# Macaron block: two routed expert layers around top-32 attention

A Trainium2 kernel in raw Bass, and a series of changes to it. Each change is traced through the code, then its result is given.

The kernel holds 32 tiles of 128 tokens in `xres` and works in 8 steps of 4 tiles: an expert layer, attention over the 32 best keys, then a second expert layer. For each step GPSIMD scatters two rows per token to `xs` by indirect DMA; SP loads blocks of 128 rows, TensorE, ScalarE and VectorE run the expert, and GPSIMD stores each block's results to `yt` by a second indirect DMA. VectorE joins the results to `xres` with their gates. `Weave` mixes the block work (`slot`) into each engine's step work through `turn()`. Ordering between engines is by explicit semaphores, with starting credits given by SP, and GPSIMD waits on its own semaphores (`ids`, `rg_done`, `idx_cp`) before it uses what it wrote.

## The inputs

The reference program's inputs, by name, type and shape:

~~~text
L0_attn_x: float32 [8, 512, 128]
L0_attn_Wq: float32 [128, 128]
L0_attn_bq: float32 [128]
L0_attn_Wk: float32 [128, 128]
L0_attn_bk: float32 [128]
L0_attn_Wv: float32 [128, 128]
L0_attn_bv: float32 [128]
L0_attn_gamma: float32 [128]
L0_attn_beta: float32 [128]
L0_ffn_ln_gamma: float32 [128]
L0_ffn_ln_beta: float32 [128]
L0_ffn_router_w: float32 [8, 128]
L0_ffn_gate_up_w: float32 [8, 768, 128]
L0_ffn_down_w: float32 [8, 128, 384]
L0_ffn_shared_gate_up_w: float32 [256, 128]
L0_ffn_shared_down_w: float32 [128, 128]
~~~

## The kernel

This version passes the check below. Parts that the changes do not touch are left out, as marked.

~~~python
import itertools
from collections import namedtuple
from contextlib import ExitStack
import concourse.bass as bass
from concourse import mybir
F32 = mybir.dt.float32
BF16 = mybir.dt.bfloat16
I32 = mybir.dt.int32
ALU = mybir.AluOpType
ACT = mybir.ActivationFunctionType
AX_X = mybir.AxisListType.X
P = 128
D = 128
NT = 32
TB = 4
STEPS = 8
GROUPS = ((3, 3, 2), (7, 1))
LISTS = ((2, 3, 6, 8), (3, 5, 6, 7, 8))
NG = sum(len(g) for g in GROUPS)
FIRST_CHAINS = (0, 1, 2, 3, 5, 8)
LATE = (3,)
EMPTY_AT = ()
RING, XRING = STEPS, 4
NE = 8
FF = 384
FC = FF // P
XW = D + 1
RESULTS = 2 * NT * P
YB = 12
EPS = 1e-5
SCALE = 128 ** -0.5
SLOPE = 0.01
TAKEN = -3.0e38
TAKEN_BELOW = -2.9e38
RSQRT_SEED = float(0x5F3759DF)
KTOP = 32
NSTEP = 3
def sums(counts):
    return tuple(itertools.accumulate(counts, initial=0))
SPARE = NE - 1
Phase = namedtuple("Phase", "layer group steps at lo hi blocks first last")
def phases():
    group = 0
    for layer in range(2):
        for lo, end in itertools.pairwise(sums(GROUPS[layer])):
            listed, at = 0, lo
            for to in (n for n in LISTS[layer] if lo < n <= end):
# ... lines 48 to 52 left out
PHASE = tuple(phases())
PHASES = len(PHASE)
FLUSHES = sums(p.last for p in PHASE)
FIRST = sums(p.blocks for p in PHASE)
STEPS_OF = tuple(p.steps for p in PHASE if p.last)
REGION = tuple(TB * n * P + P for n in STEPS_OF)
ROWS = tuple(NE * r + SPARE * P for r in REGION)
ROW0 = sums(ROWS)
GROUP_ROWS = -(-ROW0[-1] // NG)
MOST_B = max(p.blocks for p in PHASE)
Turn = namedtuple("Turn", "a A J p mixed searched routed")
def turns():
    searched = [[None] * EMPTY_AT.count(s) + [s] for s in range(STEPS)]
    a = [None, None, *itertools.chain(*searched), None, None]
    of = [(a[n], a[n - 1], a[n - 2], None if n + 1 == len(a) or a[n + 1] in LATE else a[n + 1]) for n in range(2, len(a))]
    for n, t in enumerate(of):
        yield Turn(*t, *(sum(u[k] is not None for u in of[:n + 1]) for k in (1, 0, 2)))
TURNS = tuple(turns())
ALONE = (0,) + LATE
LAST_G = STEPS_OF[-1]
RUNS = (0, FIRST[len(LISTS[0])], FIRST[-1])
WEAVE = {
# ... lines 75 to 92 left out
VALUES, AFTER, AFTER_LATE, PICKS, SHARED, SHARED_LATE = 9, 13, 12, 19, 26, 31
def block_parts(ahead=True):
    for e in range(NE):
        yield e, 4
    for lo, hi in itertools.pairwise(RUNS):
        down = lo
        if ahead:
# ... lines 100 to 115 left out
class Weave:
    def __init__(self, name, kinds, make, ahead=True):
        counts = [[0] * int(w[1:]) if w[0] == "z" else [int(w)] for w in WEAVE[name].split()]
        self.counts = itertools.chain(*counts)
        self.parts = (p for p in block_parts(ahead) if p[1] in kinds)
        self.make = make
    def __call__(self):
        for _ in range(next(self.counts)):
            self.make(*next(self.parts))
    def rest(self):
        assert next(self.counts, None) is None
        for p in self.parts:
            self.make(*p)
def macaron(nc, x, wq, bq, wk, bk, wv, bv, ga, ba, gf, bf, rw, guw, dnw, sguw, sdnw, out, xs, yt):
    ctx = ExitStack()
    with ctx:
        def sb(name, shape, dt=F32):
            return ctx.enter_context(nc.sbuf_tensor(name, shape, dt))
        def sem(name):
            return ctx.enter_context(nc.semaphore(name))
        def bank(name):
            return ctx.enter_context(nc.psum_tensor(name, [P, TB, P], F32))
# ... lines 138 to 143 left out
        ps_pf = w1[:, 1, 0:(TB + 1) * NE].rearrange("p (t e) -> p t e", e=NE)
        def ff(t):
            return t[:, 0:FC, :].rearrange("p c f -> p (c f)")
        ident = sb("ident", [P, P])
        upper = sb("upper", [P, P], BF16)
        ones = sb("ones", [P, P], BF16)
        one_f = sb("one_f", [P, P])
        first_w = sb("first_w", [P, NE])
        region0 = sb("region0", [P, NG, NE])
        blk_no = sb("blk_no", [P, MOST_B])
        blk_row = sb("blk_row", [P, MOST_B])
        result_no = sb("result_no", [P, NT, 2], I32)
        pads = sb("pads", [P, NE + SPARE, XW])
        ga_b, ba_b, bv_b = (sb(n, [P, D]) for n in ("ga_b", "ba_b", "bv_b"))
        bq_c, bk_c, gf_c, bf_c = (sb(n, [P, 1]) for n in ("bq_c", "bk_c", "gf_c", "bf_c"))
        raw_gu = sb("raw_gu", [P, NE, 2 * FC, D])
        raw_dn = sb("raw_dn", [P, NE, FF])
        raw_sm = sb("raw_sm", [P, 6, P])
        raw_rw = sb("raw_rw", [NE, D])
        gu_t = sb("gu_t", [P, NE, 2 * FF])
        dn_t = sb("dn_t", [P, NE, FF])
        sm_t = sb("sm_t", [P, 6, P])
        rw_t = sb("rw_t", [P, NE])
        sg_t, su_t, sd_t, wq_t, wk_t, wv_t = (sm_t[:, n, :] for n in range(6))
        xres = sb("xres", [P, NT, D])
        lg_all = sb("lg_all", [P, NT, NE])
        oh_all = sb("oh_all", [P, 2, NT, NE])
        m1_all = sb("m1_all", [P, NT])
        gates = sb("gates", [P, 2, NT])
        run = sb("run", [P, NE])
        bn6 = sb("bn6", [P, NT, 6])
        mv = sb("mv", [P, NT, 2])
        var_e = sb("var_e", [P, NT])
        rstd = sb("rstd", [P, NT])
        nw_t = sb("nw_t", [P, NT])
        nmr = sb("nmr", [P, NT])
        zz = [sb(f"zz{n}", [P, TB, 2, XW]) for n in range(RING)]
        nz_t = sb("nz_t", [P, TB, P])
        sel = sb("sel", [P, 2 * TB + 1, NE], BF16)
        pos = sb("pos", [P, TB, NE])
        r8 = sb("r8", [P, TB, NE])
        r8b = sb("r8b", [P, TB, NE])
        r16 = sb("r16", [P, 2, TB, NE])
        f4 = sb("f4", [P, TB])
        s_idx = [sb(f"s_idx{n}", [P, 2, TB], I32) for n in range(RING)]
        sg = sb("sg", [P, TB * P])
        sh = sb("sh", [P, TB, P])
        yg = [sb(f"yg{n}", [P, TB, 2, D]) for n in range(2)]
        raw_gu_row = raw_gu[:].rearrange("p e c d -> p (e c d)")
        ends_of_yg = sums([TB * 2 * D] * LAST_G)
        yg_last = [raw_gu_row[:, lo:lo + TB * 2 * D].rearrange("p (t c d) -> p t c d", c=2, d=D) for lo in ends_of_yg[:-1]]
        blocks_at = sums([ends_of_yg[-1], 4 * FF, YB * D])[1:]
        h_t = raw_gu_row[:, blocks_at[0]:blocks_at[1]].rearrange("p (k f) -> p k f", k=4)
        yb = raw_gu_row[:, blocks_at[1]:blocks_at[2]].rearrange("p (k d) -> p k d", k=YB)
        xn = [sb(f"xn{n}", [P, TB, D]) for n in range(XRING)]
        xn_t = sb("xn_t", [P, TB, P])
        q_t = sb("q_t", [P, TB, P])
        k_t = sb("k_t", [P, TB, P])
        v = sb("v", [P, TB, D])
        sc = sb("sc", [P, TB, P])
        top = sb("top", [P, TB, KTOP])
        wk_s = sb("wk_s", [P, TB, P])
        nmax = sb("nmax", [P, TB])
        ex = sb("ex", [P, TB, P])
        pr = sb("pr", [P, TB, P])
        psum_p = sb("psum_p", [P, TB])
        rinv = sb("rinv", [P, TB])
        pr_t = sb("pr_t", [P, TB, P])
        o = sb("o", [P, TB, D])
        rr = sb("rr", [P, TB, D])
        rn = sb("rn", [P, TB, D])
        gt = sb("gt", [P, NT, NE])
        g4 = sb("g4", [P, 6, NT])
        cnt = sb("cnt", [P, NE], I32)
        full = sb("full", [P, NE], I32)
        nbk = sb("nbk", [P, NE])
        more = sb("more", [P, NE])
        skip = sb("skip", [P, NE])
        skip_of = sb("skip_of", [P, NE])
        lead = sb("lead", [P, 1])
        listed = sb("listed", [P, NE + 1])
        bend = sb("bend", [P, NE])
        upto = sb("upto", [P, NE + 1])
        cmpb = sb("cmpb", [P, MOST_B, NE])
        cmpb2 = sb("cmpb2", [P, MOST_B, NE])
        be = sb("be", [P, MOST_B])
        bs = sb("bs", [P, MOST_B])
        tab_w = sb("tab_w", [P, FIRST[-1]], I32)
        tab_r = sb("tab_r", [P, FIRST[-1]], I32)
        ends = sb("ends", [P, NG * NE], I32)
        xin = sb("xin", [P, 4, XW])
        idx = sb("idx", [P, YB], I32)
        ws = raw_dn[:].rearrange("p (k e) f -> p k (e f)", k=4)
        x_t = sb("x_t", [P, 2, P])
        sil = sb("sil", [P, 3, FF])
        ld_f, ld_c, ld_sm, ld_qkv, ld_dn = (sem(n) for n in ("ld_f", "ld_c", "ld_sm", "ld_qkv", "ld_dn"))
        ld_gu = [sem(f"ld_gu{n}") for n in range(2)]
        ld_x = [sem(f"ld_x{n}") for n in range(len(FIRST_CHAINS) - 1)]
        cst, pc, pad_z = sem("cst"), sem("pc"), sem("pad_z")
        wt_ps, wt_a, wt_v, wq_ps, wq_v = (sem(n) for n in ("wt_ps", "wt_a", "wt_v", "wq_ps", "wq_v"))
        bn1, ag1, bn2, ag2, bn3, ag3, nw, nw2, nd = (sem(n) for n in ("bn1", "ag1", "bn2", "ag2", "bn3", "ag3", "nw", "nw2", "nd"))
        z_done, ids = sem("z_done"), sem("ids")
        nzT_ps, nzT_sb, lg_ps, lg_sb = (sem(n) for n in ("nzT_ps", "nzT_sb", "lg_ps", "lg_sb"))
        shG, shU, sg_done, shh, shD, xr_done = (sem(n) for n in ("shG", "shU", "sg_done", "shh", "shD", "xr_done"))
        rc, sel_done, pf_ps = (sem(n) for n in ("rc", "sel_done", "pf_ps"))
        scat = [sem(f"scat{n}") for n in range(RING)]
        tl, tl_e, bl, ended, tab, gts, run0, padded = (
            sem(n) for n in ("tl", "tl_e", "bl", "ended", "tab", "gts", "run0", "padded"))
        cb = sem("cb")
        yld = [sem(f"yld{n}") for n in range(2)]
        yld_last = [[sem(f"yld_last{n}_{h}") for h in range(2)] for n in range(LAST_G)]
        xn_done, xnT_ps, xnT_sb, q_ps, q_sb, k_ps, k_sb, v_ps, v_sb = (
            sem(n) for n in ("xn_done", "xnT_ps", "xnT_sb", "q_ps", "q_sb", "k_ps", "k_sb", "v_ps", "v_sb"))
        s_ps, sc_sb, tk, nm_done, ex_done, pr_done, ri_done, prT_ps, prT_sb, o_ps = (
            sem(n) for n in ("s_ps", "sc_sb", "tk", "nm_done", "ex_done", "pr_done", "ri_done", "prT_ps", "prT_sb", "o_ps"))
        o_sb = sem("o_sb")
        lr_done, rr_done, rn_done, rg_done, x2_done = (sem(n) for n in ("lr_done", "rr_done", "rn_done", "rg_done", "x2_done"))
        out_st, spare = sem("out_st"), sem("spare")
        passed = {e: sem(f"passed_{n}") for e, n in (
            (nc.vector.engine, "dve"), (nc.gpsimd.engine, "pool"), (nc.sync.engine, "sp"))}
        xin_ld = [sem(f"xin_ld{k}") for k in range(4)]
        ws_ld = [sem(f"ws_ld{k}") for k in range(4)]
        yst = [sem(f"yst{k}") for k in range(YB)]
        xT_ps, xT_sb, g_ps, u_ps, sil_done, h_done, y_ps, y_sb, idx_cp = (
            sem(n) for n in ("xT_ps", "xT_sb", "g_ps", "u_ps", "sil_done", "h_done", "y_ps", "y_sb", "idx_cp"))
        CREDITS = [(xT_ps, 4), (idx_cp, 4), (xT_sb, 3), (g_ps, 5), (u_ps, 4), (sil_done, 4), (h_done, 5),
                   (y_ps, 8), (y_sb, 6), (shh, 1), (xr_done, 1), (prT_sb, 1), (pr_done, TB), (ex_done, TB),
                   (nm_done, 1), (o_ps, 1), (o_sb, 1), (v_sb, 1), (x2_done, 1), (rn_done, TB), (cb, 2 * 2 * TB)]
        ctx.enter_context(nc.allow_low_precision(reason="rows' numbers are whole and below 2**24, exact in float32"))
        block = ctx.enter_context(nc.Block())
        N_NW = 3 + 3 * NSTEP
        FIRST_NORMS = len(FIRST_CHAINS) - 1
        ROUTE_AT, AFTER_AT = TB, 2 * TB
        N_PICK = 11
        N_ROWS = 4
        N_RC = N_PICK + N_ROWS
        N_TOP = 2 * TB * (KTOP // 8)
        N_SCAT = 2 * TB * 16
        N_CB = 2 * TB
        def apart(eng):
            eng.sem_inc(passed[eng.engine], 1)
        chain_alone, chain_at, rows_before = {}, {}, {}
        c, n_x, n_z = FIRST_NORMS, 0, STEPS
        def alone(p):
            nonlocal c, n_x
            rows_before[c], chain_alone[p] = (n_x, n_z), c
            c, n_x = c + 1, n_x + 1
        for s, f in enumerate(TURNS):
            if f.a in ALONE:
                alone(f.a)
            if f.p is not None or f.J is not None:
                rows_before[c], chain_at[s] = (n_x, n_z), c
                c, n_x, n_z = c + 1, n_x + (f.p is not None), n_z + (f.J is not None)
        ps_us = (ps_u, ps_h)
        def stored_by(B, k):
            return 16 * len(range(k, B, YB))
        def last_results(eng, n, h):
            tile, k = (PHASE[-1].lo + n) * TB, h * (TB // 2)
            rows = yt[2 * P * (tile + k):2 * P * (tile + k + TB // 2)].rearrange("(t p c) d -> p t c d", p=P, c=2)
            eng.dma_start(yg_last[n][:, k:k + TB // 2], rows).then_inc(yld_last[n][h], 16)
        def last_output(eng, n, h):
            tile = (PHASE[-1].lo + n) * TB + h * (TB // 2)
            eng.wait_ge(cb, (STEPS + PHASE[-1].lo + n) * N_CB + 2 * N_CB + (h + 1) * TB)
            eng.dma_start(out[tile:tile + TB // 2].rearrange("t p d -> p t d"), xres[:, tile:tile + TB // 2, :]).then_inc(out_st, 16)
        @block.sync
        def _(sp):
            for s, n in CREDITS:
                sp.sem_inc(s, n)
            def tokens(lo, hi, s):
                sp.dma_start(xres[:, lo:hi, :], x[lo:hi].rearrange("t p d -> p t d")).then_inc(s, 16)
            chains = list(itertools.pairwise(FIRST_CHAINS))
            for n, (lo, hi) in enumerate(chains[:3]):
                tokens(lo * TB, hi * TB, ld_x[n])
            sp.wait_ge(ld_sm, 16 * 3)
            half = NE // 2
            sp.dma_start(raw_gu[:, 0:half], guw[0:half].rearrange("e (c p) d -> p e c d", p=P)).then_inc(ld_gu[0], 16)
            sp.dma_start(raw_dn[:], dnw.rearrange("e p f -> p e f")).then_inc(ld_dn, 16)
            for n, (lo, hi) in enumerate(chains[3:], 3):
                tokens(lo * TB, hi * TB, ld_x[n])
                if n == 3:
                    sp.dma_start(raw_gu[:, half:], guw[half:].rearrange("e (c p) d -> p e c d", p=P)).then_inc(ld_gu[1], 16)
            def fill_spare(g):
                at = ROW0[g] + NE * REGION[g]
                sp.dma_start(xs[at:at + SPARE * P].rearrange("(s p) d -> p s d", p=P), pads[:, NE:, :]).then_inc(spare, 16)
                turn()
            rows, offs = {}, {}
            def several(table, at, n, most):
                _, r = nc.values_load_multi_w_load_instructions(table[0:1, bass.ds(at, n)], [mybir.EngineType.SP], min_val=0, max_val=most,
                                                                skip_runtime_bounds_check_because="the tables are made on the chip from counts within these bounds")
                return r
            def bisect(B):
                return sum(B >= f for f in FIRST) - 1
            def begin(ph):
                sp.wait_ge(tab, ph + 1)
                apart(sp)
                if PHASE[ph].last:
                    sp.wait_ge(padded, FLUSHES[ph + 1] * (16 * NE))
                    apart(sp)
                    sp.wait_ge(spare, 16 * (PHASE[ph].group + 1))
                    apart(sp)
                for J in range(PHASE[ph].at, PHASE[ph].hi):
                    R = PHASE[ph].layer * STEPS + J
                    sp.wait_ge(scat[R % RING], (R // RING + 1) * N_SCAT)
                    apart(sp)
            def read(B, table, regs, most):
                many = min(4, FIRST[bisect(B) + 1] - B)
                regs.update(enumerate(several(table, B, many, most), B))
            def slot(B, part):
                k = B % 4
                ph = bisect(B)
                if part == 0:
                    if B == 0:
                        sp.wait_ge(wt_a, 1 + 2 * NE)
# ... lines 357 to 362 left out
                else:
# ... lines 364 to 367 left out
                    if (B - FIRST[ph]) % 4 == 2 and B + 2 < FIRST[ph + 1]:
                        read(B + 2, tab_r, rows, ROW0[-1] - P)
                        read(B + 2, tab_w, offs, (NE - 1) * FF)
            turn = Weave("sp", (0, 1), slot, ahead=False)
            def fill_all(g):
                sp.wait_ge(ended, g + 1)
# ... lines 374 to 379 left out
            def stored(ph):
                for B in range(FIRST[ph + 1], FIRST[ph + 1] + YB):
                    sp.wait_ge(yst[B % YB], stored_by(FIRST[ph + 1], B % YB))
                    apart(sp)
            def results_of(tile):
                return yt[2 * P * tile:2 * P * (tile + TB)].rearrange("(t p c) d -> p t c d", p=P, c=2)
            def results(C, n, tile):
                sp.wait_ge(cb, C * N_CB + N_CB)
                apart(sp)
                sp.dma_start(yg[n][:], results_of(tile)).then_inc(yld[n], 16)
                turn()
            def output(C, tile):
                sp.wait_ge(cb, C * N_CB + 3 * N_CB)
                sp.dma_start(out[tile:tile + TB].rearrange("t p d -> p t d"), xres[:, tile:tile + TB, :]).then_inc(out_st, 16)
                turn()
            sp.wait_ge(pad_z, 1)
# ... lines 396 to 412 left out
            F = PHASE[-1].lo
# ... lines 414 to 418 left out
            for n in range(LAST_G):
                last_output(sp, n, 0)
            sp.wait_ge(out_st, 16 * (STEPS + LAST_G))
            for k in range(YB):
                sp.wait_ge(yst[k], stored_by(FIRST[-1], k))
        @block.tensor
        def _(pe):
# ... lines 426 to 432 left out
            def attention_weights():
                pe.wait_ge(ld_qkv, 16 * 3)
                pe.wait_ge(shh, STEPS + 1)
                prefixes_read(STEPS)
                for n in range(3):
                    t = pe.transpose(w1[:, n, :], raw_sm[:, 3 + n, :], ident[:])
                t.then_inc(wq_ps, 1)
            def prefixes_read(done):
                if done:
                    pe.wait_ge(rc, (done - 1) * N_RC + (N_PICK + 2))
# ... lines 443 to 450 left out
            def mix(A):
                pe.wait_ge(prT_sb, A + 2)
                pe.wait_ge(v_sb, A + 2)
                for k in range(TB):
                    t = pe.matmul(w1[:, k, :], pr_t[:, k, :], v[:, k, :], start=True, stop=True)
                t.then_inc(o_ps, 1)
            def turn_x(n, scored, done):
# ... lines 458 to 473 left out
            def queries(p):
                pe.wait_ge(wq_v, 1)
                pe.wait_ge(xnT_sb, p + 1)
                pe.matmul(w0[:], wq_t, xn_t[:], start=True, stop=True).then_inc(q_ps, 1)
            def keys(p, R, done):
                pe.wait_ge(v_sb, p + 1)
# ... lines 480 to 482 left out
                else:
                    prefixes_read(done)
                pe.matmul(w1[:], wk_t, xn_t[:], start=True, stop=True).then_inc(k_ps, 1)
            def logits(R):
                pe.wait_ge(nzT_sb, R + 1)
                for k in range(TB):
                    t = pe.matmul(ps_lg[:, k, :], nz_t[:, k, :], rw_t[:], start=True, stop=True)
                t.then_inc(lg_ps, 1)
            def values(a, done):
                pe.wait_ge(k_sb, a + 1)
                pe.wait_ge(o_sb, a + 1)
                prefixes_read(done)
                for k in range(TB):
                    t = pe.matmul(w1[:, k, :], xn_t[:, k, :], wv_t, start=True, stop=True)
                t.then_inc(v_ps, 1)
            def scores(a, done):
                pe.wait_ge(q_sb, a + 1)
                pe.wait_ge(k_sb, a + 1)
                pe.wait_ge(xr_done, done + 1)
                for k in range(TB):
                    t = pe.matmul(w0[:, k, :], q_t[:, k, :], k_t[:, k, :], start=True, stop=True)
                t.then_inc(s_ps, 1)
            def shared_up(R, a, p):
# ... lines 506 to 513 left out
                if a is None and p is None:
                    prefixes_read(R)
                pe.matmul(w0[:], sg_t, nz_t[:], start=True, stop=True).then_inc(shG, 1)
                pe.matmul(w1[:], su_t, nz_t[:], start=True, stop=True).then_inc(shU, 1)
            def prefixes(R, listed):
                pe.wait_ge(sel_done, R + 1)
                pe.wait_ge(shh, R + 2)
                pe.wait_ge(lg_sb, listed)
                pe.matmul(ps_pf, upper[:], sel[:, TB:, :], start=True, stop=False)
                for n in range(1, TB + 1):
                    t = pe.matmul(ps_pf, ones[:], sel[:, TB - n:2 * TB + 1 - n, :], start=False, stop=(n == TB))
                t.then_inc(pf_ps, 1)
            def shared_down(R):
                pe.wait_ge(shh, R + 2)
                for k in range(TB):
                    t = pe.matmul(w0[:, k, :], sh[:, k, :], sd_t, start=True, stop=True)
                t.then_inc(shD, 1)
            def expert(e):
# ... lines 532 to 546 left out
            def weights(B):
                return pe.value_load(tab_w[0:1, bass.ds(B, 1)], min_val=0, max_val=(NE - 1) * FF)
            def slot(B, part):
# ... lines 550 to 559 left out
                elif part == 1:
# ... lines 561 to 563 left out
                    for c in range(FC):
                        t = pe.matmul(ps_g[k][:, c, :], ws[:, k4, c * P:(c + 1) * P], x_t[:, k, :], start=True, stop=True)
                    t.then_inc(g_ps, 1)
                elif part == 2:
                    pe.wait_ge(h_done, B + 4)
                    for c in range(FC):
                        t = pe.matmul(ps_us[k][:, c, :], ws[:, k4, FF + c * P:FF + (c + 1) * P], x_t[:, k, :], start=True, stop=True)
                    t.then_inc(u_ps, 1)
                    held[B] = weights(B)
# ... lines 573 to 598 left out
            for f in TURNS:
# ... lines 600 to 602 left out
                R = None if J is None else STEPS + J
# ... lines 604 to 647 left out
        def _(act):
# ... lines 649 to 662 left out
            def expert(e):
                for n, to in ((0, gu_t[:, e, 0:FF]), (2, dn_t[:, e, :])):
                    use = 3 * e + n
                    act.wait_ge(wt_ps, 2 + use)
                    act.copy(to, ff(weight_banks[use % len(weight_banks)])).then_inc(wt_a, 1)
# ... lines 668 to 684 left out
            def first_rows(R):
                norm_z(R, R * TB, R * TB, max(n for n in range(FIRST_NORMS) if FIRST_CHAINS[n] <= R))
            def turn_p(A):
                act.wait_ge(prT_ps, A + 1)
                act.copy(pr_t[:], w1[:]).then_inc(prT_sb, 1)
# ... lines 690 to 697 left out
            def turn_x(a):
                act.wait_ge(xnT_ps, a + 1)
                act.copy(xn_t[:], w0[:]).then_inc(xnT_sb, 1)
            def turn_z(R):
                act.wait_ge(nzT_ps, R + 1)
                act.activation(nz_t[:], w1[:], ACT.Identity, bias=bf_c[:], scale=gf_c[:]).then_inc(nzT_sb, 1)
            def queries(a):
                act.wait_ge(q_ps, a + 1)
                act.activation(q_t[:], w0[:], ACT.Identity, bias=bq_c[:]).then_inc(q_sb, 1)
            def keys(a):
                act.wait_ge(k_ps, a + 1)
                act.activation(k_t[:], w1[:], ACT.Identity, bias=bk_c[:]).then_inc(k_sb, 1)
            def logits(R, tile):
                act.wait_ge(lg_ps, R + 1)
                act.copy(lg_all[:, bass.ds(tile, TB), :], ps_lg).then_inc(lg_sb, 1)
            def scores(a):
                act.wait_ge(s_ps, a + 1)
                act.wait_ge(nm_done, a + 1)
                act.wait_ge(ex_done, (a + 1) * TB)
                act.copy(sc[:], w0[:]).then_inc(sc_sb, 1)
            def norm_r(A):
                act.wait_ge(nw2, A * (N_NW + 1) + (N_NW + 1))
                act.wait_ge(x2_done, A + 1)
                for k in range(TB):
                    act.activation(rn[:, k, :], rr[:, k, :], ACT.Identity,
                                   bias=nmr[:, AFTER_AT + k:AFTER_AT + k + 1], scale=rstd[:, AFTER_AT + k:AFTER_AT + k + 1]).then_inc(rn_done, 1)
                    turn()
            def shared(R):
                act.wait_ge(shG, R + 1)
                act.wait_ge(shh, R + 1)
                act.activation(sg[:], w0[:].rearrange("p t d -> p (t d)"), ACT.Silu).then_inc(sg_done, 1)
            def exps(a):
                act.wait_ge(nm_done, a + 2)
                act.wait_ge(pr_done, (a + 1) * TB)
                for k in range(TB):
                    act.activation(ex[:, k, :], sc[:, k, :], ACT.Exp, bias=nmax[:, k:k + 1], scale=SCALE).then_inc(ex_done, 1)
                    turn()
            def gates_of_layer(n):
                for k, count in ((0, 1), (1, 7)):
                    act.wait_ge(tl, n * 9 + count)
                    t, s = ((gt[:], gt[:]), (g4[:, 4, :], g4[:, 3, :]))[k]
                    act.activation(t, s, ACT.Exp).then_inc(tl_e, 1)
                    turn()
# ... lines 741 to 832 left out
        def _(dve):
            dve.memset(pads[:, :, 0:D], 0.0).then_inc(pad_z, 1)
            def expert(e):
                use = 3 * e + 1
                dve.wait_ge(wt_ps, 2 + use)
                dve.tensor_copy(gu_t[:, e, FF:2 * FF], ff(weight_banks[use % len(weight_banks)])).then_inc(wt_v, 1)
            def row(t):
                return t.rearrange("p t d -> p (t d)")
            def res(tile, k):
                return row(xres[:, bass.ds(tile + k, 1), :])
            def links(chain, at):
                n = [0]
                def link(ins, by=1):
                    n[0] += by
                    ins.then_inc(chain, by)
                    dve.wait_ge(chain, at + n[0])
                return link, n
# ... lines 850 to 857 left out
            def stats_before(a, tile):
                dve.wait_ge(cb, a * N_CB + 3 * N_CB)
                apart(dve)
                stats(lambda k: res(tile, k), 0, bn1, ag1, a * TB, turn)
            def stats_after(A):
                dve.wait_ge(rr_done, A + 1)
                apart(dve)
                stats(lambda k: rr[:, k, :], AFTER_AT, bn2, ag2, A * TB, turn)
            def stats_route(R, A, tile):
                dve.wait_ge(x2_done, A + 2)
                apart(dve)
                stats(lambda k: res(tile, k), ROUTE_AT, bn3, ag3, R * TB, turn)
            N_NORM = 2 + 3 * NSTEP
            def newton(n, chain, at, lo, mid, hi):
# ... lines 872 to 883 left out
                if n == 1:
                    u = dve.tensor_scalar(y.bitcast(I32), w.bitcast(I32), -0.5, RSQRT_SEED, ALU.mult, ALU.add)
                elif n % 3 == 2:
                    u = dve.scalar_tensor_tensor(t, y, -0.5, y, ALU.mult, ALU.mult)
# ... lines 888 to 894 left out
            def centre(lo, hi, done):
                dve.scalar_tensor_tensor(nmr[:, lo:hi], mv[:, lo:hi, 0], -1.0, rstd[:, lo:hi], ALU.mult, ALU.mult).then_inc(done, 1)
            def norms_after(n, A):
                if n == 0:
                    dve.wait_ge(ag2, A * TB + TB)
                if n < N_NORM:
                    newton(n, nw2, A * (N_NW + 1), AFTER_AT, AFTER_AT + TB, AFTER_AT + TB)
                else:
                    centre(AFTER_AT, AFTER_AT + TB, nw2)
            def first_stats(R):
                if R in FIRST_CHAINS:
                    dve.wait_ge(ld_x[FIRST_CHAINS.index(R)], 16)
                stats(lambda k: res(R * TB, k), R * TB, bn3, ag3, R * TB, turn)
            def first_norms(J, lo, hi):
                dve.wait_ge(ag3, hi)
                for m in range(N_NORM):
                    newton(m, nw, J * N_NW, lo, lo, hi)
                    turn()
                centre(lo, hi, nd)
                turn()
            def bc(t):
                return t.rearrange("p (t o) -> p t o", o=1).broadcast_to([P, TB, NE])
            def tokens(t):
                return t.rearrange("p (o e) -> p o e", o=1).broadcast_to([P, TB, NE])
# ... lines 919 to 951 left out
            def shared(R):
                dve.wait_ge(shU, R + 1)
                dve.wait_ge(sg_done, R + 1)
                dve.tensor_tensor(sh[:].rearrange("p t d -> p (t d)"), sg[:], w1[:].rearrange("p t d -> p (t d)"),
                                  ALU.mult).then_inc(shh, 1)
                turn()
# ... lines 958 to 972 left out
            def shared_joins(R, tile):
                dve.wait_ge(shD, R + 1)
                xr = xres[:, bass.ds(tile, TB), :]
                dve.scalar_tensor_tensor(xr, w0[:], 0.5, xr, ALU.mult, ALU.add).then_inc(xr_done, 1)
                turn()
            def gates_of_layer(l):
                chained, n = links(tl, l * 9)
                def link(ins):
                    chained(ins)
                    turn()
# ... lines 983 to 997 left out
            def region(g):
                return row(region0[:, bass.ds(g, 1), :])
            def region_ends(g):
                dve.tensor_copy(ends[:, bass.ds(g * NE, NE)], run[:]).then_inc(ended, 1)
# ... lines 1002 to 1006 left out
                def link(ins):
                    chained(ins)
                    turn()
                bn = blk_no[:, 0:nb].rearrange("p (b o) -> p b o", o=1).broadcast_to([P, nb, NE])
                def every(t):
                    return t.rearrange("p (o e) -> p o e", o=1).broadcast_to([P, nb, NE])
# ... lines 1013 to 1051 left out
            def start_group(g):
                dve.tensor_copy(run[:], region(g)).then_inc(run0, 1)
                dve.wait_ge(run0, g + 1)
            def combine(C, n, tile):
                dve.wait_ge(yld[n], (C - n) * 8 + 16)
                join(C, yg[n], tile)
# ... lines 1058 to 1064 left out
            def joined(y, tile, c, k):
                dve.scalar_tensor_tensor(res(tile, k), y[:, k, c, :], gates[:, c, bass.ds(tile + k, 1)],
                                         res(tile, k), ALU.mult, ALU.add).then_inc(cb, 1)
            def last_joins(n, h):
                J = PHASE[-1].lo + n
# ... lines 1070 to 1082 left out
            def values(a):
                dve.wait_ge(v_ps, a + 1)
                dve.wait_ge(o_ps, a + 1)
                dve.tensor_tensor(v[:], w1[:], bv_b[:].rearrange("p (o d) -> p o d", o=1).broadcast_to([P, TB, D]),
                                  ALU.add).then_inc(v_sb, 1)
# ... lines 1088 to 1139 left out
            def first_chain(n):
                lo, hi = FIRST_CHAINS[n], FIRST_CHAINS[n + 1]
                for J in range(lo, hi):
                    first_stats(J)
                first_norms(n, lo * TB, hi * TB)
# ... lines 1145 to 1158 left out
            gates_of_layer(0)
            dve.wait_ge(gts, 1)
            def norms(n, J, p, R):
                if n == 0:
                    for b, ag in ((p, ag1), (R, ag3)):
                        if b is not None:
                            dve.wait_ge(ag, b * TB + TB)
                lo, hi = 0 if p is not None else ROUTE_AT, ROUTE_AT + TB if R is not None else ROUTE_AT
                if n == N_NORM:
                    centre(lo, hi, nd)
                    return
                if n == 1:
                    if p is not None:
                        dve.wait_ge(xn_done, rows_before[J][0] * TB)
                    dve.wait_ge(z_done, rows_before[J][1] * TB)
                newton(n, nw, J * N_NW, lo, ROUTE_AT, hi)
            def before(p):
                combine(p, p % 2, p * TB)
                stats_before(p, p * TB)
            def rows_now(p):
                for m in range(N_NORM + 1):
                    norms(m, chain_alone[p], p, None)
                    turn()
            for s, f in enumerate(TURNS):
                a, A, Jr, p = f[:4]
                if a in ALONE:
                    before(a)
                    rows_now(a)
                if p is not None:
                    before(p)
                R, rt = (None, None) if Jr is None else (STEPS + Jr, Jr * TB)
                after = AFTER if a is not None else AFTER_LATE
                if R is not None:
                    stats_route(R, Jr, rt)
                def between(m):
                    if m <= N_NORM and s in chain_at:
                        norms(m, chain_at[s], p, R)
                    if m == VALUES and a is not None:
                        values(a)
                    if m == after and A is not None:
                        leaky(A, A % XRING)
                    if m == after + 1 and A is not None:
                        stats_after(A)
                    if after + 2 <= m <= after + 2 + N_NORM and A is not None:
                        norms_after(m - (after + 2), A)
                    if PICKS <= m <= PICKS + N_PICK and R is not None:
                        pick(m - PICKS, R, rt)
                    if m == (SHARED if a is not None else SHARED_LATE) and R is not None:
                        shared(R)
                    turn()
                if a is not None:
                    search(a, between)
                    probabilities(a)
                else:
                    for m in range(N_TOP):
                        between(m)
                if R is not None:
                    for m in range(N_ROWS):
                        rows(m, R, s_idx[R % RING], rt)
                    shared_joins(R, rt)
                if Jr is not None:
                    after_step(1, Jr)
            gates_of_layer(1)
            dve.wait_ge(gts, 2)
            for J in range(PHASE[-1].lo):
                combine(STEPS + J, J % 2, J * TB)
            turn.rest()
            for n in range(LAST_G):
                for h in range(2):
                    last_joins(n, h)
        @block.gpsimd
        def _(pool):
            pool.memset(upto[:], 0.0)
            pool.memset(listed[:], 0.0)
            pool.memset(sel[:], 0.0).then_inc(pc, 1)
            pool.memset(one_f[:], 1.0).then_inc(pc, 1)
            pool.memset(ones[:], 1.0).then_inc(pc, 1)
            pool.wait_ge(pc, 3)
            pool.affine_select(out=ident[:], in_=one_f[:], compare_op=ALU.is_equal, fill=0.0, base=0,
                               pattern=[[-1, P]], channel_multiplier=1)
            pool.affine_select(out=upper[:], in_=ones[:], compare_op=ALU.is_ge, fill=0.0, base=-1,
                               pattern=[[1, P]], channel_multiplier=-1)
            def count(t, pattern, base=0, rows=0):
                return pool.iota(t, pattern=pattern, base=base, channel_multiplier=rows, allow_small_or_imprecise_dtypes=True)
            count(first_w[:], [[-1, NE]], NE)
            for g in range(NG):
                count(region0[:, g, :], [[REGION[g], NE]], ROW0[g])
            count(blk_row[:], [[P, MOST_B]])
            count(blk_no[:], [[1, MOST_B]])
            count(result_no[:], [[2 * P, NT], [1, 2]], 0, 2)
            count(pads[:, :, D].bitcast(I32), [[P, NE + SPARE]], RESULTS, 1).then_inc(pc, 1)
            pool.wait_ge(pc, 4)
            pool.nop().then_inc(cst, 1)
            def wide(t):
                return t[:].rearrange("p (o d) -> p o d", o=1).broadcast_to([P, TB, D])
            def number(R, n, tile):
                pool.wait_ge(rc, R * N_RC + N_RC)
                apart(pool)
                pool.tensor_copy(zz[n][:, :, :, D].bitcast(I32), result_no[:, tile:tile + TB, :]).then_inc(ids, 1)
                pool.wait_ge(ids, R + 1)
                apart(pool)
            def scatter(n, turn=lambda: None):
                for k in range(TB):
                    for c in range(2):
                        pool.indirect_dma_start(xs, bass.IndirectOffsetOnAxis(s_idx[n][:, c, k:k + 1], 0),
                                                zz[n][:, k, c, :], None).then_inc(scat[n], 16)
                        turn()
            def attended(A, tile):
                pool.wait_ge(rn_done, A * TB + 2 * TB)
                pool.tensor_tensor(rn[:], rn[:], wide(ga_b), ALU.mult).then_inc(rg_done, 1)
                pool.wait_ge(rg_done, A * 2 + 1)
                pool.tensor_tensor(rn[:], rn[:], wide(ba_b), ALU.add).then_inc(rg_done, 1)
                pool.wait_ge(rg_done, A * 2 + 2)
                xr = xres[:, bass.ds(tile, TB), :]
                pool.tensor_tensor(xr, xr, rn[:], ALU.add).then_inc(x2_done, 1)
                turn()
            def slot(B, part):
                k4, ky = B % 4, B % YB
                if part == 0:
                    pool.wait_ge(xT_ps, B + 5)
                    if B >= YB:
                        pool.wait_ge(yst[ky], stored_by(B, ky))
                    apart(pool)
                    pool.tensor_copy(idx[:, ky:ky + 1], xin[:, k4, D:D + 1].bitcast(I32)).then_inc(idx_cp, 1)
                else:
                    pool.wait_ge(y_sb, B + 7)
                    pool.wait_ge(idx_cp, B + 5)
                    apart(pool)
                    pool.indirect_dma_start(yt, bass.IndirectOffsetOnAxis(idx[:, ky:ky + 1], 0),
                                            yb[:, ky, :], None).then_inc(yst[ky], 16)
            turn = Weave("pool", (0, 3), slot)
            for R in range(STEPS):
                number(R, R % RING, R * TB)
                turn()
                scatter(R % RING, turn)
            pool.wait_ge(ld_c, 16 * 5)
            for a, A, J, *_ in TURNS:
                if A is not None:
                    attended(A, A * TB)
                if J is not None:
                    number(STEPS + J, J % RING, J * TB)
                    turn()
                    scatter(J % RING, turn)
            turn.rest()
def kernel(L0_attn_x, L0_attn_Wq, L0_attn_bq, L0_attn_Wk, L0_attn_bk, L0_attn_Wv, L0_attn_bv, L0_attn_gamma,
           L0_attn_beta, L0_ffn_ln_gamma, L0_ffn_ln_beta, L0_ffn_router_w, L0_ffn_gate_up_w, L0_ffn_down_w,
           L0_ffn_shared_gate_up_w, L0_ffn_shared_down_w):
    import numpy as np
    import concourse.bacc as bacc
    from concourse.bass_utils import run_bass_kernel_spmd
    nc = bacc.Bacc("TRN2", target_bir_lowering=False, num_devices=1)
    given = dict(x=np.ascontiguousarray(L0_attn_x).reshape(NT, P, D), wq=L0_attn_Wq, bq=L0_attn_bq, wk=L0_attn_Wk,
                 bk=L0_attn_bk, wv=L0_attn_Wv, bv=L0_attn_bv, ga=L0_attn_gamma, ba=L0_attn_beta, gf=L0_ffn_ln_gamma,
                 bf=L0_ffn_ln_beta, rw=L0_ffn_router_w, guw=L0_ffn_gate_up_w, dnw=L0_ffn_down_w,
                 sguw=L0_ffn_shared_gate_up_w, sdnw=L0_ffn_shared_down_w)
    arrays = {f"in_{n}": np.ascontiguousarray(a) for n, a in given.items()}
    args = [nc.dram_tensor(n, a.shape, mybir.dt.from_np(a.dtype), kind="ExternalInput").ap() for n, a in arrays.items()]
    out = nc.dram_tensor("out", (NT, P, D), F32, kind="ExternalOutput").ap()
    xs = nc.dram_tensor("rows", (NG * GROUP_ROWS, XW), F32).ap()
    yt = nc.dram_tensor("results", (RESULTS + (NE + SPARE) * P, D), F32).ap()
    macaron(nc, *args, out, xs, yt)
    r = run_bass_kernel_spmd(nc, [arrays], core_ids=[0])
    return r.results[0]["out"].reshape(L0_attn_x.shape)
~~~

## The check

Each version is built for the chip and then run in the instruction-level simulator with its race detector on. The run must end, and the outputs must be finite and agree with the reference within bounds. A version can fail by a data race (a PSUM bank conflict among them), a semaphore race, a deadlock, NaN or inf, wrong values, a read of memory that it has not written, or a refusal by the build. The simulator fills memory that was never written with NaN and refuses most reads of bytes that still belong to an earlier tile.

## Change 1, to the kernel above

This one passes the check and is taken as given; a later change starts from it.

~~~diff
--- before.py
+++ after.py
@@ -236,6 +236,7 @@
         ws = raw_dn[:].rearrange("p (k e) f -> p k (e f)", k=4)
         x_t = sb("x_t", [P, 2, P])
         sil = sb("sil", [P, 3, FF])
+        still = sb("still", [P, 2, 200], I32)
         ld_f, ld_c, ld_sm, ld_qkv, ld_dn = (sem(n) for n in ("ld_f", "ld_c", "ld_sm", "ld_qkv", "ld_dn"))
         ld_gu = [sem(f"ld_gu{n}") for n in range(2)]
         ld_x = [sem(f"ld_x{n}") for n in range(len(FIRST_CHAINS) - 1)]
@@ -1292,6 +1293,7 @@
                 turn()
                 scatter(R % RING, turn)
             pool.wait_ge(ld_c, 16 * 5)
+            in_turns = True
             for a, A, J, *_ in TURNS:
                 if A is not None:
                     attended(A, A * TB)
~~~

## Change 2, on top of change 1

~~~diff
--- before.py
+++ after.py
@@ -236,7 +236,7 @@
         ws = raw_dn[:].rearrange("p (k e) f -> p k (e f)", k=4)
         x_t = sb("x_t", [P, 2, P])
         sil = sb("sil", [P, 3, FF])
-        still = sb("still", [P, 2, 200], I32)
+        still = sb("still", [P, 350], I32)
         ld_f, ld_c, ld_sm, ld_qkv, ld_dn = (sem(n) for n in ("ld_f", "ld_c", "ld_sm", "ld_qkv", "ld_dn"))
         ld_gu = [sem(f"ld_gu{n}") for n in range(2)]
         ld_x = [sem(f"ld_x{n}") for n in range(len(FIRST_CHAINS) - 1)]
@@ -1252,6 +1252,8 @@
             pool.nop().then_inc(cst, 1)
             def wide(t):
                 return t[:].rearrange("p (o d) -> p o d", o=1).broadcast_to([P, TB, D])
+            def apart_in_time():
+                pool.iota(still[:], pattern=[[1, 350]], base=0, channel_multiplier=0)
             def number(R, n, tile):
                 pool.wait_ge(rc, R * N_RC + N_RC)
                 apart(pool)
@@ -1263,6 +1265,8 @@
                     for c in range(2):
                         pool.indirect_dma_start(xs, bass.IndirectOffsetOnAxis(s_idx[n][:, c, k:k + 1], 0),
                                                 zz[n][:, k, c, :], None).then_inc(scat[n], 16)
+                        if in_turns:
+                            apart_in_time()
                         turn()
             def attended(A, tile):
                 pool.wait_ge(rn_done, A * TB + 2 * TB)
@@ -1287,7 +1291,10 @@
                     apart(pool)
                     pool.indirect_dma_start(yt, bass.IndirectOffsetOnAxis(idx[:, ky:ky + 1], 0),
                                             yb[:, ky, :], None).then_inc(yst[ky], 16)
+                    if in_turns:
+                        apart_in_time()
             turn = Weave("pool", (0, 3), slot)
+            in_turns = False
             for R in range(STEPS):
                 number(R, R % RING, R * TB)
                 turn()
~~~

The change reshapes `still` to `[P, 350]` and adds `apart_in_time`, an iota over it, issued after each indirect DMA in `scatter` and `slot` while `in_turns` is true. Two things are to be checked: whether `in_turns` is bound before `scatter` or `slot` first reads it, and whether each write of `still` is ordered after the previous write of the same bytes.

Python looks `in_turns` up in the enclosing GPSIMD function when `scatter` or `slot` runs. `in_turns = False` stands before `for R in range(STEPS):`, and both functions are called only from that loop on, `slot` through `turn`. The version it starts from sets `in_turns = True` before the loop over `TURNS`. The name is bound at every read, and iotas are issued from the loop over `TURNS` on.

`apart_in_time` writes all 350 columns of `still` and has no `then_inc`, so a Pool wait can cover an iota only through a later Pool instruction. In `scatter` the DMA between two iotas raises `scat[n]`, which Pool never awaits. `number` awaited `ids` before the first DMA. In `slot`, `idx_cp` covers work up to the block's copy, not an iota issued after it, and `yst` names a DMA issued before that slot's iota.

So an iota rewrites `still` with nothing ordering it after the one before, a data race. On the chip every iota writes equal numbers and nothing reads them; only the detector's rule is broken.

Verdict: it fails with a data race.

Result: the version failed with a data race.

~~~text
RaceCondition: Single-core race (core 0)
WRITE(still) without proper synchronization with prior op WRITE(still) which is Pool instruction #211, but this WRITE is only synchronized with Pool instructions through #208.
Prior Instruction I-18393 :  PL Iota out=[dt.int32@still_set:[[350, 128], [1, 350]]] pattern=[[1, 350]] base=0 channel_multiplier=0 
Current Instruction I-18404 :  PL Iota out=[dt.int32@still_set:[[350, 128], [1, 350]]] pattern=[[1, 350]] base=0 channel_multiplier=0 
~~~

## Change 3, to the kernel above

~~~diff
--- before.py
+++ after.py
@@ -236,6 +236,7 @@
         ws = raw_dn[:].rearrange("p (k e) f -> p k (e f)", k=4)
         x_t = sb("x_t", [P, 2, P])
         sil = sb("sil", [P, 3, FF])
+        still = sb("still", [P, 2, 200], I32)
         ld_f, ld_c, ld_sm, ld_qkv, ld_dn = (sem(n) for n in ("ld_f", "ld_c", "ld_sm", "ld_qkv", "ld_dn"))
         ld_gu = [sem(f"ld_gu{n}") for n in range(2)]
         ld_x = [sem(f"ld_x{n}") for n in range(len(FIRST_CHAINS) - 1)]
@@ -258,7 +259,7 @@
             sem(n) for n in ("s_ps", "sc_sb", "tk", "nm_done", "ex_done", "pr_done", "ri_done", "prT_ps", "prT_sb", "o_ps"))
         o_sb = sem("o_sb")
         lr_done, rr_done, rn_done, rg_done, x2_done = (sem(n) for n in ("lr_done", "rr_done", "rn_done", "rg_done", "x2_done"))
-        out_st, spare = sem("out_st"), sem("spare")
+        out_st, spare, rested = sem("out_st"), sem("spare"), sem("rested")
         passed = {e: sem(f"passed_{n}") for e, n in (
             (nc.vector.engine, "dve"), (nc.gpsimd.engine, "pool"), (nc.sync.engine, "sp"))}
         xin_ld = [sem(f"xin_ld{k}") for k in range(4)]
@@ -1251,6 +1252,12 @@
             pool.nop().then_inc(cst, 1)
             def wide(t):
                 return t[:].rearrange("p (o d) -> p o d", o=1).broadcast_to([P, TB, D])
+            rests = itertools.count()
+            def apart_in_time():
+                n = next(rests)
+                if n >= 2:
+                    pool.wait_ge(rested, n - 1)
+                pool.iota(still[:, n % 2, :], pattern=[[1, 200]], base=0, channel_multiplier=0).then_inc(rested, 1)
             def number(R, n, tile):
                 pool.wait_ge(rc, R * N_RC + N_RC)
                 apart(pool)
@@ -1262,6 +1269,7 @@
                     for c in range(2):
                         pool.indirect_dma_start(xs, bass.IndirectOffsetOnAxis(s_idx[n][:, c, k:k + 1], 0),
                                                 zz[n][:, k, c, :], None).then_inc(scat[n], 16)
+                        apart_in_time()
                         turn()
             def attended(A, tile):
                 pool.wait_ge(rn_done, A * TB + 2 * TB)
~~~

The change adds a semaphore `rested` and a two-half tensor `still`, and after each indirect DMA in `scatter` issues an iota into alternating halves. Two things are to be checked: whether `pool.wait_ge(rested, n - 1)` orders each iota after the earlier one into the same half of `still`, and whether every such wait is met by iotas already issued, so that GPSIMD cannot stall.

Iota n writes half `n % 2`, and the last writer of that half is iota n - 2. Before it stands `pool.wait_ge(rested, n - 1)`. Iotas 0 to n - 1 have been issued by then, each raising `rested` by 1, so at most one is unfinished. The Trainium skill ("TensorE: Matmul & The Clock Gate") calls GPSIMD strict FIFO per Q7 core, and its "GPSIMD Engine Reference" has an instruction complete when all eight cores are done. Iota n - 1 therefore cannot finish before n - 2, and the unfinished one can only be n - 1, in the other half. Iotas 0 and 1 need no wait, as their halves are fresh.

`scatter` runs 8 times in the first loop and 8 times for `J` from 0 to 7, with 2 × 4 iotas each, so n ends at 127. The wait before iota n asks for n - 1 of the n already ahead of it in the same queue. Those iotas depend on nothing behind them, so every wait is met and GPSIMD moves on.

Verdict: it passes the check.

Result: the version passed the check.

## Change 4, on top of change 3

~~~diff
--- before.py
+++ after.py
@@ -236,7 +236,7 @@
         ws = raw_dn[:].rearrange("p (k e) f -> p k (e f)", k=4)
         x_t = sb("x_t", [P, 2, P])
         sil = sb("sil", [P, 3, FF])
-        still = sb("still", [P, 2, 200], I32)
+        still = sb("still", [P, 2, 350], I32)
         ld_f, ld_c, ld_sm, ld_qkv, ld_dn = (sem(n) for n in ("ld_f", "ld_c", "ld_sm", "ld_qkv", "ld_dn"))
         ld_gu = [sem(f"ld_gu{n}") for n in range(2)]
         ld_x = [sem(f"ld_x{n}") for n in range(len(FIRST_CHAINS) - 1)]
@@ -1257,7 +1257,7 @@
                 n = next(rests)
                 if n >= 2:
                     pool.wait_ge(rested, n - 1)
-                pool.iota(still[:, n % 2, :], pattern=[[1, 200]], base=0, channel_multiplier=0).then_inc(rested, 1)
+                pool.iota(still[:, n % 2, :], pattern=[[1, 350]], base=0, channel_multiplier=0).then_inc(rested, 1)
             def number(R, n, tile):
                 pool.wait_ge(rc, R * N_RC + N_RC)
                 apart(pool)
@@ -1269,7 +1269,6 @@
                     for c in range(2):
                         pool.indirect_dma_start(xs, bass.IndirectOffsetOnAxis(s_idx[n][:, c, k:k + 1], 0),
                                                 zz[n][:, k, c, :], None).then_inc(scat[n], 16)
-                        apart_in_time()
                         turn()
             def attended(A, tile):
                 pool.wait_ge(rn_done, A * TB + 2 * TB)
@@ -1294,6 +1293,7 @@
                     apart(pool)
                     pool.indirect_dma_start(yt, bass.IndirectOffsetOnAxis(idx[:, ky:ky + 1], 0),
                                             yb[:, ky, :], None).then_inc(yst[ky], 16)
+                    apart_in_time()
             turn = Weave("pool", (0, 3), slot)
             for R in range(STEPS):
                 number(R, R % RING, R * TB)
~~~

The change widens each half of `still` to 350 elements and moves the call of `apart_in_time` from `scatter` to the end of the result store in `slot`. Two things are to be checked: whether the larger `still` fits in SBUF beside the other tensors, and whether the count from `rests` and the waits on `rested` still order every two iotas into one half.

Tensors of printed size take 204,840 bytes per partition, and two halves of 350 int32 take 2,800. The Trainium skill ("SBUF — State Buffer") gives about 208 KiB usable, so about 5,200 bytes remain for tensors sized in blocks: 80 bytes for each of `MOST_B` and 8 for each of `FIRST[-1]`. Two layers of 64 full blocks, with `SPARE` = 7 partial ones in each of 5 groups, make 163 blocks, or 1,304 bytes. That leaves about 3,900, enough for 40 blocks in one phase, and the longest span in `LISTS` is 3 steps, 24 full blocks and 7 partial. The tensor fits.

`Weave("pool", (0, 3), slot)` passes only parts 0 and 3, so the `else` branch calls `apart_in_time` once per block, and `scatter` no longer does. The numbers from `rests` still rise by one per iota. Iota n waits for n - 1 of the n increments ahead of it. Each Q7 core runs its queue in order, so iota n - 2, the last writer of the half, is done. The waits need only earlier iotas and are met.

Verdict: it passes the check.

Result: the version passed the check.
